# A change to a kernel

A Trainium2 kernel in raw Bass. Each change is traced through the code before it is run; then its result is given, and at the end why.

## The inputs

From the reference program:

~~~python
kernel_name = 'mk_gnn_preln_d4_gnn_r32_9c6296'
~~~

The reference program's inputs, by name, type and shape:

~~~text
x: float32 [3125, 128]
src: int32 [50000]
dst: int32 [50000]
edge_attr_16: float32 [50000, 16]
edge_attr_4: float32 [50000, 4]
edge_attr_8: float32 [50000, 8]
node_type_4: int32 [3125]
L1_gnn_W1: float32 [160, 128]
L1_gnn_b1: float32 [128]
L1_gnn_W2: float32 [128, 128]
L1_gnn_b2: float32 [128]
L2_gnn_W_l: float32 [128, 128]
L2_gnn_b_l: float32 [128]
L2_gnn_W_r: float32 [128, 128]
L2_gnn_b_r: float32 [128]
L2_gnn_att: float32 [4, 32]
L2_gnn_bias: float32 [128]
L3_gnn_W_up_s: float32 [32, 32]
L3_gnn_W_up_v: float32 [32, 32]
L3_gnn_W_r1: float32 [8, 8]
L3_gnn_W_r2: float32 [8, 128]
L3_gnn_W_dn_s: float32 [64, 64]
L3_gnn_W_dn_v: float32 [64, 32]
L3_gnn_W_sk_s: float32 [4, 32, 64]
L3_gnn_W_sk_v: float32 [4, 32, 32]
~~~

## The kernel

This version passes the check below. Parts that the changes do not touch are left out, as marked.

~~~python
from contextlib import ExitStack
import concourse.bass as bass
from concourse import mybir
F32 = mybir.dt.float32
BF16 = mybir.dt.bfloat16
I32 = mybir.dt.int32
F32R = mybir.dt.float32r
ALU = mybir.AluOpType
ACT = mybir.ActivationFunctionType
AX = mybir.AxisListType.X
P = 128
NODES, D = 3125, 128
EDGES = 50000
NBLK = -(-NODES // P)
NPAD = NBLK * P
NT = -(-EDGES // P)
NV = NT + NBLK - 1
VB = 5
NB = NV // VB
DEPTH = 3
SB = 4
NS = -(-NV // SB)
CHUNKS = 5
CB = NBLK // CHUNKS
PEEL = 5
LAST = ((NB - 1) % DEPTH, (NB - 1) // DEPTH)
VG = -(-NV // P)
VW = VG * P
HEADS, C = 4, 32
# ... lines 30 to 45 left out
SUBW = 16
SUBS = NPAD // SUBW
PER_BLK = P // SUBW
SPAN = 32
SLOTS = SUBS + -(-NT // SPAN) - 1
OVER = SLOTS - SUBS
# ... lines 52 to 63 stand in the diff
HW = D + 2
SA = 17
GRP = 7
# ... lines 67 to 71 left out
RG = -(-NV // VPG)
ROWS_RING = 5
GROUPS = ((0, 0, 64), (0, 64, 128), (1, 0, 64), (1, 64, 128), (2, 0, 64), (2, 64, 96), (2, 96, 128), (3, 0, NV - 3 * P))
# ... lines 75 to 81 stand in the diff
    with ctx:
        def sb(name, shape, dt=F32):
            return ctx.enter_context(nc.sbuf_tensor(name, shape, dt))
# ... lines 85 to 104 left out
        HB = place("HB", [P, NBLK * HW])
        H = HB[:, 0:NBLK * D].rearrange("p (b d) -> p b d", b=NBLK)
# ... lines 107 to 112 left out
        AT = place("AT", [P, ROWS, NV + 1])
        EI = place("EI", [P, 5, VW])
# ... lines 115 to 118 left out
        OH = place("OH", [P, DEPTH, VB, P])
        dst_rows = place("dst_rows", [P, VG, 3, P])
        invalid_neg = place("invalid_neg", [P, VG, P])
        begins = place("begins", [P, 4 * NT + 600])
        low_sums = sb("low_sums", [P, 2, HW])
        sum_words = low_sums[0:1, 0, 0:NS].bitcast(I32)
        node_of_row = sb("node_of_row", [P, OBLK, NBLK])
        jumps = sb("jumps", [P, OVER])
        src_idx = sb("src_idx", [P, NV + 1], I32)
        gather_idx = sb("gather_idx", [P, DEPTH, VB], I32)
        block_words = sb("block_words", [1, NB], I32)
# ... lines 130 to 134 left out
        zeros_b = sb("zeros_b", [P, KEYS], BF16)
        stv = sb("stv", [P, 8, GA])
        stvi = sb("stvi", [P, GA], I32)
        bv = sb("bv", [P, GA])
        small = sb("small", [P, 8, NBLK])
# ... lines 140 to 144 left out
        means = sb("means", [P, NBLK, 32])
# ... lines 146 to 148 left out
        rowi = begins[0:1, 0:2 * NT + 600].bitcast(I32)
        rowf = begins[0:1, 2 * NT + 600:4 * NT + 600]
# ... lines 151 to 159 left out
        PS = ctx.enter_context(nc.psum_tensor("PS", [P, 8, 512], F32))
        PSF = PS[:, :, :].rearrange("p a b -> p (a b)")
        def view(t, offset, dims, parts=P, dt=None):
            t, at = t if isinstance(t, tuple) else (t, 0)
            width = 1
            for n in t.shape[1:]:
                width *= n
            return bass.AP(t, offset + at, [[width, parts]] + [list(d) for d in dims])
        def adj(slot):
            return lambda c, m: exact((RX, slot * ABLK + c * m), [[1, m]])
# ... lines 170 to 172 left out
        H0 = view(HB, 0, [[HW, NBLK], [1, HW]])
# ... lines 174 to 176 left out
        assert HIGH0_AT + NPAD <= 7680 and (NBLK - IN_AT) * D + OBLK * 2 * HW <= 4 * NT + 600
        def high(p, c):
            return (AT, PART1_AT + c * D) if p else (SCR, HIGH0_AT + c * D)
        def low(p, c):
            if p == 0:
                return HB, c * HW
            return (AT, PART1_AT + (NBLK + c) * D) if c < IN_AT else (begins, (c - IN_AT) * D)
        def over_sums(j):
            return begins, (NBLK - IN_AT) * D + j * 2 * HW
        def sel_tile(m):
            return EI, m % SEL_RING * P
        def exact(at, dims, parts=P):
            tensor, offset = at
            name = [n for n, u in (("HB", HB), ("RX", RX), ("SCR", SCR), ("AT", AT), ("EI", EI), ("G", G), ("begins", begins)) if u is tensor][0]
            return bass.AP(ALL_R, SIZES[name][0] + offset, [[ALL_W, parts]] + [list(d) for d in dims])
        def both(p, c, w):
            first, second = (high(p, c), low(p, c)) if p else (low(p, c), high(p, c))
            gap = exact(second, [[1, 1]]).offset - exact(first, [[1, 1]]).offset
# ... lines 195 to 197 left out
        scratch = zeros_b[:, 0:2 * D].bitcast(F32)
        KS = view(OH, 0, [[NVA + 1, 2], [1, NVA + 1]])
        WORD_AT = RING * ABLK
# ... lines 201 to 209 stand in the diff
        assert all((m * 171 >> 12) == m // (RING * PER_BLK) for m in range(SUBS))
        def wide(at, n):
            return exact((RX, 0), [[WIDE, NBLK], [1, 64 * SUBW]])[:, :, bass.ds(at, n)]
# ... lines 213 to 216 left out
            return view(G, g * 2 * P, [[1, 2 * P]])
        def key_hot(v):
            r = v % HOTS
# ... lines 220 to 227 stand in the diff
            nodes = list(range(NBLK)) if i % 2 else list(range(NBLK - 1, -1, -1))
            for b in list(range(NBLK, SBLK)) + nodes:
                n = len(STEPS)
# ... lines 231 to 238 left out
                slot = holds.index(b)
                used[slot] = n
                STEPS.append((i, b, slot, fetch, last))
        N_STEP = len(STEPS)
        ROWS_OF = [P if b < SBLK - 1 else SLOTS * SUBW - b * P for b in range(SBLK)]
        stored = lambda r: len(range(r, SBLK, RING))
        SPREAD = FULL - FIRST
        BATCH_OF = [list(range(NB * (n - FIRST) // SPREAD, NB * (n + 1 - FIRST) // SPREAD)) if FIRST <= n < FULL else [] for n in range(N_STEP)]
        assert sum(BATCH_OF, []) == list(range(NB))
# ... lines 248 to 258 left out
        assert 2 * NSRC + LA <= 1280
# ... lines 260 to 274 left out
        def fill_copy(f):
            g, j = FILLS[f]
            n = 1 if j == 1 else 4
            if j < 2:
                w = P
                dst = view(EI, 4 * j * VW + g * P, [[VW, n], [1, w]])
# ... lines 281 to 330 left out
        SIZE = [min(SB, NV - SB * j) for j in range(NS)]
# ... lines 332 to 378 left out
        def skip_sum(b):
            return view(AT, (SH + 4) * (NV + 1) + b * OUTW, [[1, OUTW]]) if b < KEPT else view(HB, (b - KEPT) * OUTW, [[1, OUTW]])
        assert KEPT * OUTW <= (ROWS - SH - 4) * (NV + 1)
        def bc(ap_tensor, offset, dims, parts=P):
            return view(ap_tensor, offset, dims, parts)
        S = {}
        def s(name):
            if name not in S:
                S[name] = sem(name)
            return S[name]
        block = ctx.enter_context(nc.Block())
        def batches(eng, body):
            for k in range(NB):
                body(k, k % DEPTH, k // DEPTH)
        uses = lambda p: (NB - 1 - p) // DEPTH + 1
# ... lines 394 to 399 left out
        def gate(eng):
            eng.sem_inc(s("gates_passed"))
# ... lines 402 to 412 left out
        def _(sp):
# ... lines 414 to 420 left out
            sp.dma_start(rowi[:, 2 * NT:2 * NT + VW], block_of_visit.rearrange("g v -> (g v)").rearrange("(o n) -> o n", o=1)).then_inc(s("blocks_in"), 16)
# ... lines 422 to 429 left out
                             view(RX, 20 * P + g * P // 2, [[1, P // 2]]).bitcast(mybir.dt.int16)).then_inc(s("near_stored"), 16)
            for g in range(2, VG):
                store_radial_rows(g)
# ... lines 433 to 439 stand in the diff
            for r in range(RING):
                sp.wait_ge(s(f"block_moved{r}"), 16 * stored(r))
            sp.wait_ge(s("vectors_moved"), 16)
            for n, (i, b, slot, fetch, last) in enumerate(STEPS):
# ... lines 444 to 446 left out
                if fetch:
                    sp.wait_ge(s("block_summed"), last + 1)
                    m = NBLK * ROWS_OF[b]
                    sp.dma_start(exact((RX, slot * ABLK), [[1, m]]).bitcast(F32), adjacency[b][:, 0:m]).then_inc(s(f"block_moved{slot}"), 16)
# ... lines 451 to 457 left out
            sp.wait_ge(s("attrs_summed"), NB)
            sp.dma_start(view(AT, SPECIES_AT + NPAD + SPECIES * OUTW, [[1, VW]], 1).bitcast(I32),
                         block_of_visit.rearrange("g v -> (g v)").rearrange("(o n) -> o n", o=1)).then_inc(s("blocks_in"), 16)
            for i in range(2):
# ... lines 462 to 466 left out
                if i == 0:
                    sp.wait_ge(s("attrs_summed"), NB)
# ... lines 469 to 474 left out
                    for k in range(NS + DEPTH):
# ... lines 476 to 480 left out
                        if k >= DEPTH:
                            n = k - DEPTH
                            slot, w = n % ROWS_RING, SIZE[n] * D
                            sp.wait_ge(s(f"score_gathered{slot}"), 16 * SB * (n // ROWS_RING) + 16 * SIZE[n])
                            sp.dma_start(gathered_rows[:, n * SB * D:n * SB * D + w], score_rows(slot).rearrange("p a b -> p (a b)")[:, 0:w]).then_inc(s(f"rows_stored{slot}"), 16)
# ... lines 486 to 496 left out
                if i == 1:
                    def load_hidden(k, p, m):
                        if late(k, DEPTH):
                            sp.wait_ge(s("conv_weights_made"), k - DEPTH + 1)
                        sp.dma_start(bc(SCR, CH_AT + p * P, [[1, P]], 8 * VB),
                                     radial_hidden[bass.ds(k * 8 * VB, 8 * VB), :]).then_inc(s(f"hidden_back{p}"), 16)
# ... lines 503 to 511 left out
        def _(pool):
# ... lines 513 to 515 left out
            pool.iota(stvi[:], pattern=[[P, GA]], base=0, channel_multiplier=1).then_inc(s("constants_made"), 1)
# ... lines 517 to 519 left out
            pool.memset(AT[:, 16:17, :], 1.0).then_inc(s("constants_made"), 1)
            pool.iota(iota_h[:, 0:NSRC], pattern=[[1, NSRC]], base=1, channel_multiplier=0).then_inc(s("constants_made"), 1)
            pool.iota(iota_h[:, NSRC:NSRC + P], pattern=[[1, P]], base=0, channel_multiplier=0).then_inc(s("constants_made"), 1)
            pool.memset(zeros_b[:], 0.0).then_inc(s("constants_made"), 1)
# ... lines 524 to 529 stand in the diff
                pool.indirect_dma_start(built_ids(g), None, edge_ids, at).then_inc(s("built_ids_in"), 16)
            pool.wait_ge(s("tiles_found"), 1)
            for g in range(VG):
                at = bass.IndirectOffsetOnAxis(ap=tvi[:, g:g + 1], axis=0)
                pool.indirect_dma_start(id_rows(g), None, edge_ids, at).then_inc(s("ids_in"), 16)
            for g in range(VG):
                at = bass.IndirectOffsetOnAxis(ap=tvi[:, g:g + 1], axis=0)
                if g >= 2:
# ... lines 538 to 543 stand in the diff
            for k in range(NS):
                i, m = k % ROWS_RING, k // ROWS_RING
                if k >= ROWS_RING:
                    pool.wait_ge(s("z_read"), k - ROWS_RING + 1)
                    pool.wait_ge(s(f"rows_stored{i}"), 16 * m)
                for q in range(SIZE[k]):
                    v = SB * k + q
                    pool.indirect_dma_start(score_rows(i)[:, q], None, tables[0],
                                            bass.IndirectOffsetOnAxis(ap=src_idx[:, v:v + 1], axis=0)).then_inc(s(f"score_gathered{i}"), 16)
            pool.wait_ge(s("species_loaded"), 32)
            pool.tensor_copy(view(AT, SPECIES_AT, [[1, NPAD]]), view(AT, SPECIES_AT, [[1, NPAD]]).bitcast(I32)).then_inc(s("species_ready"), 1)
            for i, name in ((1, "conv"),):
                pool.wait_ge(s("table_written"), written(i + 1))
                def gather(k, p, m):
# ... lines 558 to 562 left out
                    for q in range(VB):
                        pool.indirect_dma_start(G[:, p, q, :], None, tables[i],
                                                bass.IndirectOffsetOnAxis(ap=gather_idx[:, p, q:q + 1], axis=0)
# ... lines 566 to 568 left out
        def _(act):
            load_all(act)
            def deviation(n):
                act.wait_ge(s("var_ready"), n + 1)
                act.activation(small[:, 4, :], small[:, 3, :], ACT.Sqrt).then_inc(s("std_ready"), 1)
            def norm_part(n):
# ... lines 575 to 578 left out
                for b in range(4 * ACT_GROUPS):
                    ins = act.activation(to[:, b, :], X[:, b, :], ACT.Relu, bias=small[:, 2, b:b + 1], scale=small[:, 5, b:b + 1])
                    if b % 4 == 3:
                        ins.then_inc(s("normed_act"), 1)
            def copy_idx(name, k, p, m):
# ... lines 584 to 586 left out
                act.copy(gather_idx[:, p, :], src_idx[:, bass.ds(VB * k, VB)]).then_inc(s(f"{name}_idx_ready"), 1)
            def copy_fills(first, last):
                for f in range(first, last):
                    act.wait_ge(s("fill_turned"), f + 1)
                    dst, src = fill_copy(f)
                    act.copy(dst, src).then_inc(s("fill_copied_act"), 1)
            act.wait_ge(s("constants_made"), 11)
            copy_fills(0, KINDS_AT)
            for g in range(GA):
                w = min(P, NVA + 1 - g * P)
                act.wait_ge(s("keys_turned"), g + 1)
                act.copy(KS[:, :, g * P:g * P + w], PS[:, key_bank(g), 0:2 * P].rearrange("p (j v) -> p j v", j=2)[:, :, 0:w]).then_inc(s("keys_copied"), 1)
            copy_fills(KINDS_AT, LAST_ATTRS)
# ... lines 600 to 608 stand in the diff
                act.wait_ge(s("means_turned"), g + 1)
                act.copy(view(SCR, g * 512, [[1, w]], 32), PS[0:32, 4 + g % 2, 0:w]).then_inc(s("mt_ready"), 1)
            def copy_picked(g):
                act.wait_ge(s("mt_ready"), 7 + g)
                act.wait_ge(s("src_means_picked"), g + 2)
                act.copy(view(SCR, g * NSRC, [[1, NSRC]], 16), PS[0:16, 6 + g % 2, 0:NSRC]).then_inc(s("mt_ready"), 1)
            def dst_hot(k):
# ... lines 616 to 618 left out
                act.copy(attr_parts(p)[:, :, 0:16], view(AT, VB * k, [[1, VB], [NV + 1, 16]]))
                for q in range(VB):
                    ins = act.activation(OHD(p)[:, q], iota[:], ACT.Abs, bias=view(EI, 3 * VW + VB * k + q, [[1, 1]]), scale=-1.0)
                ins = act.activation(hot_src(p, VB - 1), iota_h[:, 0:NSRC], ACT.Abs, bias=view(EI, 2 * VW + VB * k + VB - 1, [[1, 1]]), scale=-1.0)
# ... lines 623 to 626 left out
            def copy_low(n):
                i, b = STEPS[n][0:2]
                w = HW if i == 0 else D
# ... lines 630 to 632 left out
                act.copy(low_sums[0:ROWS_OF[b], n % 2, 0:w], PS[0:ROWS_OF[b], n % 2, 0:w]).then_inc(s("low_copied"), 1)
            def select_over(n):
                i, b = STEPS[n][0:2]
                u = n - OBLK * (i + 1)
                if u >= 2:
                    act.wait_ge(s("block_summed"), (u - 2) // NBLK * SBLK + OBLK + (u - 2) % NBLK + 1)
                for j in range(OBLK):
                    tile = view(sel_tile(OBLK * u + j), 0, [[1, P]])
                    act.activation(tile, iota[:], ACT.Abs, bias=node_of_row[:, j, b:b + 1], scale=-1.0).then_inc(s("sel_made"), 1)
                    act.wait_ge(s("sel_made"), 2 * (OBLK * u + j) + 1)
                    act.activation(exact(sel_tile(OBLK * u + j), [[1, P]]), tile, ACT.Relu, bias=1.0, scale=-1.0).then_inc(s("sel_made"), 1)
            act.wait_ge(s("near_stored"), 16 * VG)
            for j in range(SLOTS // 2):
                word = act.value_load(pair_words[0:1, j:j + 1], min_val=0, max_val=(RING * PER_BLK + OVER) << 16)
                act.wait_ge(s("visit_built"), (word & 1023) + 1)
                b = 2 * j // PER_BLK
                if 2 * j % PER_BLK == 0 and RING <= b < NBLK:
                    act.wait_ge(s(f"block_moved{b % RING}"), 16 * (b // RING))
                for q in range(2):
# ... lines 652 to 660 stand in the diff
                    if STEPS[n + 1][1] < NBLK:
                        select_over(n + 1)
                    if n + 1 == FIRST:
# ... lines 664 to 682 left out
            def sum_one_hot(j):
# ... lines 684 to 687 left out
                for q in range(n):
                    ins = act.activation(hot[:, q], iota[:], ACT.Abs, bias=view(EI, 3 * VW + v + q, [[1, 1]]), scale=-1.0)
# ... lines 690 to 695 left out
                act.copy(view(*padded(j), [[PAD, n], [HEADS, 2], [1, HEADS]]), view(HT, v * HEADS, [[HEADS, n], [MS_AT, 2], [1, HEADS]]))
# ... lines 697 to 731 left out
            def weights_and_hot(k, p):
                act.wait_ge(s("conv_weights_made"), k + 1)
                act.copy(bc(SCR, W_AT + p * VB * P, [[1, VB * P]]), bc(PS, 5 * 512, [[1, VB * P]])).then_inc(s("conv_weights"), 1)
# ... lines 735 to 764 left out
        def _(dve):
            steps = [0]
            def done(ins):
                steps[0] += 1
                ins.then_inc(s("dve_step"), 1)
                dve.wait_ge(s("dve_step"), steps[0])
# ... lines 771 to 778 left out
            def norm(n):
# ... lines 780 to 788 left out
                dve.tensor_scalar(small[:, 3, :], mean_var[:, :, 1], LN_EPS, None, ALU.add).then_inc(s("var_ready"), 1)
                dve.wait_ge(s("std_ready"), n + 1)
                done(dve.reciprocal(small[:, 5, :], small[:, 4, :]))
                dve.scalar_tensor_tensor(small[:, 2, :], mean_var[:, :, 0], -1.0, small[:, 5, :], ALU.mult, ALU.mult).then_inc(s("norm_scales"), 1)
# ... lines 793 to 820 left out
            cmp = view(HB, 0, [[NT, GA + 2], [1, NT]])
            crossed = view(HB, 2820, [[OVER, 2], [1, OVER]])
            begun = view(HB, 2860, [[OVER, 2], [1, OVER]])
            per_part = lambda i, n, w: view(stv, i * GA, [[1, n], [0, w]])
            done(dve.tensor_tensor(jumps[:], view(PS, 3 * 512 + SPAN - 1, [[SPAN, OVER]]), iota[:, 1:1 + OVER], ALU.add))
            dve.tensor_tensor(begun, view(jumps, 0, [[0, 2], [1, OVER]]), view(bv, 0, [[1, 2], [0, OVER]]), ALU.is_equal)
            done(dve.tensor_tensor(crossed, view(jumps, 0, [[0, 2], [1, OVER]]), view(bv, 0, [[1, 2], [0, OVER]]), ALU.is_le))
            dve.tensor_reduce(stv[:, 6, 0:2], begun, AX, ALU.add)
            done(dve.tensor_reduce(stv[:, 1, 0:2], crossed, AX, ALU.add))
            dve.tensor_tensor(cmp[:, 0:GA], view(PS, 2 * 512, [[0, GA], [1, NT]]), view(bv, 0, [[1, GA], [0, NT]]), ALU.is_lt)
            done(dve.tensor_tensor(stv[:, 2, 0:2], bv[:, 0:2], stv[:, 1, 0:2], ALU.subtract))
# ... lines 832 to 835 left out
            done(dve.scalar_tensor_tensor(turn, turn, -float(RING * PER_BLK), stv[:, 2, 0:2], ALU.mult, ALU.add))
            done(dve.tensor_tensor(stv[:, 3, 0:2], stv[:, 1, 0:2], turn, ALU.subtract))
            done(dve.tensor_scalar(stv[:, 3, 0:2], stv[:, 3, 0:2], float(RING * PER_BLK - 1), None, ALU.add))
            done(dve.tensor_tensor(stv[:, 6, 0:2], stv[:, 6, 0:2], stv[:, 3, 0:2], ALU.mult))
            done(dve.tensor_tensor(stv[:, 6, 0:2], stv[:, 6, 0:2], turn, ALU.add))
            done(dve.tensor_tensor(cmp[:, GA:GA + 2], view(PS, 3 * 512, [[0, 2], [1, NT]]), per_part(2, 2, NT), ALU.is_le))
            done(dve.tensor_scalar(stv[:, 1, 0:2], stv[:, 1, 0:2], float(SPAN), float(SPAN), ALU.mult, ALU.add))
            done(dve.tensor_tensor(stv[:, 1, 0:2], stv[:, 1, 0:2], stv[:, 2, 0:2], ALU.add))
            dve.tensor_reduce(view(stv, 0, [[1, GA]]), cmp[:, 0:GA], AX, ALU.add)
            done(dve.tensor_reduce(stv[:, 4, 0:2], cmp[:, GA:GA + 2], AX, ALU.add))
# ... lines 846 to 848 left out
            done(dve.tensor_tensor(stv[:, 3, :], bv[:], stv[:, 0, :], ALU.subtract))
            done(dve.tensor_scalar(stv[:, 3, :], stv[:, 3, :], float(SUBS - 1), None, ALU.min))
# ... lines 851 to 853 left out
            done(dve.tensor_scalar(stv[:, 4, :].bitcast(I32), stvi[:], SPAN.bit_length() - 1, None, ALU.arith_shift_right))
            done(dve.tensor_copy(stv[:, 4, :], stv[:, 4, :].bitcast(I32)))
            done(dve.tensor_tensor(stv[:, 4, :], stv[:, 4, :], stv[:, 3, :], ALU.add))
            dve.tensor_scalar(stv[:, 2, 0:2], stv[:, 2, 0:2], float(NVA), None, ALU.min).then_inc(s("merge_found"), 1)
# ... lines 858 to 863 left out
            done(dve.tensor_tensor(tv[:, 3, :], tv[:, 0, :], tv[:, 2, :], ALU.subtract))
            done(dve.tensor_scalar(tv[:, 4, :], tv[:, 3, :], float(NBLK - 1), None, ALU.min))
            dve.tensor_scalar(tv[:, 5, :], tv[:, 4, :], -float(P), None, ALU.mult).then_inc(s("blocks_ready"), 1)
# ... lines 867 to 883 stand in the diff
            key_word = lambda i: view(HB, i * GA * P, [[P, GA], [1, P]])
            dve.tensor_scalar(key_word(0).bitcast(I32), ids_of(0), 3, SUBW * 32 - SUBW, ALU.logical_shift_right, ALU.bitwise_and)
            dve.tensor_scalar(key_word(1).bitcast(I32), ids_of(1), SUBW - 1, None, ALU.bitwise_and)
            done(dve.tensor_scalar(key_word(2).bitcast(I32), ids_of(1), 4, None, ALU.logical_shift_right))
            done(dve.tensor_tensor(key_word(0).bitcast(I32), key_word(0).bitcast(I32), key_word(1).bitcast(I32), ALU.bitwise_or))
            dve.tensor_scalar(key_word(1).bitcast(I32), ids_of(0), P - 1, None, ALU.bitwise_and)
# ... lines 890 to 892 left out
            for g in range(GA):
                dve.scalar_tensor_tensor(key_rows(g)[:, 0:P], view(HB, (2 * GA + g) * P, [[1, P]]), stv[:, 3, g:g + 1], view(HB, g * P, [[1, P]]),
                                         ALU.is_equal, ALU.mult).then_inc(s("keys_ready"), 1)
            dve.wait_ge(s("keys_ready"), GA)
            dve.wait_ge(s("blocks_in"), 16)
            B0 = 2 * NT
            done(dve.tensor_copy(block_words[:], view(begins, B0, [[VB, NB]], 1).bitcast(I32)))
            for q in range(1, VB):
                done(dve.tensor_scalar(rowi[:, 0:NB], view(begins, B0 + q, [[VB, NB]], 1).bitcast(I32), 5 * q, None, ALU.logical_shift_left))
                done(dve.tensor_tensor(block_words[:], block_words[:], rowi[:, 0:NB], ALU.bitwise_or))
# ... lines 903 to 906 left out
            kind_word = lambda i: view(HB, i * VG * P, [[P, VG], [1, P]])
# ... lines 908 to 922 left out
            dve.tensor_scalar(st[1], vc, 64.0, None, ALU.add)
            dve.tensor_scalar(invalid_neg[:], vb, 1.0, BIG, ALU.subtract, ALU.mult)
            done(dve.tensor_tensor(va, id_part(1), id_part(2), ALU.not_equal))
# ... lines 926 to 931 stand in the diff
            dve.wait_ge(s("constants_made"), 8)
            def one_hot(dst, kind, k):
                return dve.tensor_tensor(dst, view(iota, 0, [[0, VB], [1, P]]), view(EI, kind * VW + VB * k, [[1, VB], [0, P]]), ALU.is_equal)
            dve.wait_ge(s("constants_made"), 10)
            dve.wait_ge(s("keys_copied"), GA)
            for i in range(2):
                dve.wait_ge(s(f"radial_rows_stored{i}"), 32)
            for v in range(NVA):
                if v >= HOTS:
                    dve.wait_ge(s("visit_built"), v - HOTS + 1)
                dve.tensor_scalar(src_hot(v), iota_h[:, NSRC:NSRC + P], KS[:, 1, v:v + 1], None, ALU.is_equal)
                dve.tensor_scalar(key_hot(v), iota_h[:, 0:KEYS], KS[:, 0, v:v + 1], None, ALU.is_equal).then_inc(s("visit_hot"), 1)
            dve.wait_ge(s("normed_act"), ACT_GROUPS)
            sixteenth, rest, over_rows = stv[:, 7, 0:2], stv[:, 5, 1:2], stv[:, 6, 0:2]
            over_sub = view(SCR, HIGH0_AT, [[1, OVER]])
            in_slot = view(SCR, HIGH0_AT + 16, [[OVER, 2], [1, OVER]])
            done(dve.tensor_tensor(over_sub, jumps[:], iota[:, 1:1 + OVER], ALU.subtract))
            done(dve.tensor_scalar(rest, stv[:, 5, 0:1], -float(SUBW), bv[:, 0:1], ALU.mult, ALU.add))
            done(dve.tensor_scalar(sixteenth, iota[:, 0:2], float(PER_BLK), stv[:, 5, 0:1], ALU.mult, ALU.add))
            done(dve.tensor_tensor(in_slot, view(iota, 0, [[0, 2], [1, OVER]]), per_part(7, 2, OVER), ALU.is_equal))
            done(dve.tensor_tensor(in_slot, in_slot, view(SCR, HIGH0_AT, [[0, 2], [1, OVER]]), ALU.mult))
            done(dve.tensor_reduce(over_rows, in_slot, AX, ALU.add))
            done(dve.tensor_scalar(over_rows, over_rows, float(SUBW), rest, ALU.mult, ALU.add))
            for j in range(OBLK):
                done(dve.tensor_scalar(node_of_row[:, j], iota[:, 0:NBLK], -float(P), over_rows[:, j:j + 1], ALU.mult, ALU.add))
            high0, low0 = exact((SCR, HIGH0_AT), [[D, NBLK], [1, D]]), exact((HB, 0), [[HW, NBLK], [1, D]])
            dve.memset(exact((SCR, HIGH0_AT + NBLK * D), [[1, 2]]).bitcast(F32), 0.0)
            dve.memset(exact((HB, D), [[HW, NBLK], [1, HW - D]]).bitcast(F32), 1.0)
            for j in range(OBLK):
                dve.memset(exact(over_sums(j), [[1, 2 * HW]]).bitcast(F32), 0.0)
            dve.tensor_copy(high0, H0[:, :, 0:D])
# ... lines 963 to 969 stand in the diff
            def attr_batch(k):
                p = k % 2
                if k >= 2:
# ... lines 973 to 980 left out
                def src_hot_of(q):
                    return dve.tensor_scalar(hot_src(p, q), iota_h[:, 0:NSRC], view(EI, 2 * VW + VB * k + q, [[1, 1]]), None, ALU.is_equal)
                dve.tensor_tensor(view(G, GROUP_AT, [[GRP, VB], [1, GRP]]), view(iota, 0, [[0, VB], [1, GRP]]),
                                  view(EI, VW + VB * k, [[1, VB], [0, GRP]]), ALU.is_equal)
                split = mark(dve.tensor_scalar(half(HIGH_AT).bitcast(I32), attrs(SA).bitcast(I32), 12, 12, ALU.logical_shift_right,
                                               ALU.logical_shift_left))
                src_hot_of(0)
                dve.wait_ge(s("dve_step"), split)
                split = mark(dve.tensor_tensor(half(LOW_AT), attrs(SA), half(HIGH_AT), ALU.subtract))
                dve.tensor_tensor(into(0), member, by_group(HIGH_AT), ALU.mult)
                dve.wait_ge(s("dst_hot"), 2 * k + 1)
                left_made = mark(dve.tensor_tensor(left, attrs(16), part16(0), ALU.subtract))
# ... lines 993 to 997 left out
                left_made = mark(dve.tensor_tensor(left, left, part16(1), ALU.subtract))
# ... lines 999 to 1002 left out
            def split_sums(n):
                i, b = STEPS[n][0:2]
                w = HW if i == 0 else D
# ... lines 1006 to 1009 left out
                if i == 0:
                    dve.tensor_copy(exact((tensor, at + D), [[1, HW - D]], m), lower[:, D:HW])
# ... lines 1012 to 1014 left out
                dve.tensor_tensor(exact((tensor, at + w), [[1, D]], m), scratch[0:m], exact((tensor, at), [[1, D]], m).bitcast(F32),
                                  ALU.subtract).then_inc(s("over_split"), 1)
                dve.wait_ge(s("over_split"), OBLK * i + b - NBLK + 1)
            def update_node(n):
                i, b = STEPS[n][0:2]
                w = HW if i == 0 else D
                u = n - OBLK * (i + 1)
# ... lines 1022 to 1036 left out
                if i < LAYERS - 1:
                    added = mark(added)
                    dve.wait_ge(s("dve_step"), split)
                    dve.tensor_tensor(exact(low(1 - p, b), [[1, D]]), scratch, part(high(1 - p, b)), ALU.subtract).then_inc(s("block_updated"), 1)
# ... lines 1041 to 1046 left out
            def attr_means():
                dve.wait_ge(s("attrs_summed"), NB)
# ... lines 1049 to 1057 left out
                dve.tensor_tensor(means[:, :, 16:32], means[:, :, 16:32], view(inv_deg, NBLK, [[1, NBLK], [0, 16]]), ALU.mult).then_inc(s("means_ready"), 1)
# ... lines 1059 to 1098 left out
            for g in range(7):
# ... lines 1100 to 1103 left out
                if (4 * g + w) // CB > 4 * g // CB:
                    dve.wait_ge(s("xl_copied"), g + 1)
                    dve.memset(small[:, 6, :], 0.0).then_inc(s("table_ready"), 1)
# ... lines 1107 to 1114 left out
            def hot_by_dst(k):
# ... lines 1116 to 1119 left out
                dve.tensor_scalar(view(OH, k % DEPTH * VB * P, [[1, w]]), near(k % DEPTH)[:, 0:w], tv[:, 0, 0:1], None, ALU.is_equal).then_inc(s("z_hot"), 1)
# ... lines 1121 to 1181 left out
            def pack_words():
# ... lines 1183 to 1185 left out
                shifted = view(AT, at + VW, [[1, NS]], 1).bitcast(I32)
# ... lines 1187 to 1191 left out
                dve.memset(small[:, 6, :], 0.0).then_inc(s("sum_words_made"), 1)
            def scan_visits(i):
                g, p0, p1 = GROUPS[i]
                n = p1 - p0
                masked = rows_of(HB, p0, n, 0, [[P, HEADS], [1, P]])
                flat = lambda t, at, step=1: rows_of(t, p0, n, at + (HEADS * P - 1 if step < 0 else 0), [[step, HEADS * P]])
# ... lines 1198 to 1204 left out
                dve.tensor_copy(rows_of(HT, p0, n, END_AT + 4, [[1, 4]]), rows_of(HB, p0, n, SUF_AT, [[P, 4]])).then_inc(s("to_turn"), 1)
# ... lines 1206 to 1225 left out
            def take_carries(i):
# ... lines 1227 to 1237 left out
                dve.memset(small[:, 6, :], 0.0).then_inc(s("to_turn"), 1)
# ... lines 1239 to 1248 left out
            def place_maxima(i):
                g, p0, p1 = GROUPS[i]
                n, v0 = p1 - p0, STARTS[i]
                if i:
# ... lines 1253 to 1255 left out
                    dve.tensor_tensor(dif, view(PS, Z_PS + 12, [[1, HEADS]]), dif, ALU.subtract).then_inc(s("turned_read"), 1)
                    dve.wait_ge(s("turned_read"), 5 * i + 5)
                    dve.tensor_scalar(arg, dif, view(AT, KEEP_AT + i, [[1, 1]]), None, ALU.mult).then_inc(s("maxima_placed"), 1)
                else:
                    dve.sem_inc(s("turned_read"))
                m = view(HT, MS_AT + v0 * HEADS, [[HEADS, n], [1, HEADS]])
                dve.tensor_tensor(m, m, view(EI, 4 * VW + v0, [[1, n], [0, HEADS]]), ALU.mult).then_inc(s("maxima_placed"), 1)
            def rescale(i):
# ... lines 1264 to 1274 left out
                dve.tensor_tensor(both[:, HEADS:8], both[:, HEADS:8], view(AT, ARG_AT, [[1, HEADS]]), ALU.subtract).then_inc(s("rescaled"), 1)
# ... lines 1276 to 1309 left out
            dve.tensor_tensor(old, old, node_max[:], ALU.subtract).then_inc(s("self_below_max"), 1)
# ... lines 1311 to 1334 left out
            for g in range(7):
# ... lines 1336 to 1339 left out
                if (4 * g + w // P) // CB > 4 * g // CB:
                    dve.wait_ge(s("up_copied"), g // 2 + 1)
                    dve.wait_ge(s("up_copied_act"), (g + 1) // 2)
                    dve.memset(small[:, 6, g:g + 1], 0.0).then_inc(s("table_ready"), 1)
# ... lines 1344 to 1408 left out
            dve.memset(small[:, 7, :], 0.0).then_inc(s("messages_summed"), 1)
            for b in range(NBLK):
                dve.wait_ge(s("update_made"), b + 1)
                dve.scalar_tensor_tensor(view(SCR, b * OUTW, [[1, OUTW]]), PS[:, 4 + b % 4, 0:OUTW], 0.5 * 32.0 ** -0.5, skip_sum(b), ALU.mult, ALU.add).then_inc(s("update_copied"), 1)
                if b + 1 in [b1 for b0, b1 in END_PARTS]:
                    dve.wait_ge(s("update_copied"), b + 1)
                    dve.memset(small[:, 7, :], 0.0).then_inc(s("update_ready"), 1)
# ... lines 1416 to 1427 left out
        def _(pe):
# ... lines 1429 to 1448 left out
            for g in range(GA):
# ... lines 1450 to 1458 left out
            def turn_fills(first, last):
                for f in range(first, last):
# ... lines 1461 to 1463 left out
                    if f == KINDS_AT:
                        pe.wait_ge(s("kinds_ready"), 1)
                        pe.wait_ge(s("keys_copied"), GA)
# ... lines 1467 to 1478 left out
            pe.wait_ge(s("words_made"), 1)
            for g in range(GA):
                pe.wait_ge(s("keys_ready"), g + 1)
                if g >= 4:
                    pe.wait_ge(s("keys_copied"), g - 3)
                for j in range(2):
# ... lines 1485 to 1498 stand in the diff
                word = pe.value_load(block_words[0:1, k:k + 1])
                pe.wait_ge(s("attrs_hot"), k + 1)
                pe.wait_ge(s("dst_hot"), 2 * k + 2)
                for q in range(VB):
                    for j in range(PARTS_L):
                        pe.matmul(PS[0:LA, 2, 0:NSRC], grouped(p, j)[:, q * LA:(q + 1) * LA], hot_src(p, q),
                                  start=False, stop=False, skip_group_check=True)
                for q in range(VB):
                    b = (word >> (5 * q)) & 31
                    ins = pe.matmul(PSF[:, bass.ds(b * DSLOT + 4 * 512, 48)], OHD(p)[:, q], attr_parts(p)[:, q],
                                    start=False, stop=False, skip_group_check=True)
                ins.then_inc(s("attrs_summed"), 1)
            def turn_means(g):
# ... lines 1512 to 1514 left out
                for b in range(w):
                    ins = pe.transpose(PS[0:32, 4 + g % 2, b * P:(b + 1) * P], means[:, 4 * g + b, :], ident[:])
                ins.then_inc(s("means_turned"), 1)
            def pick_means(g):
                if g == 0:
                    pe.wait_ge(s("means_ready"), 3)
                if g >= 2:
# ... lines 1522 to 1528 stand in the diff
                    pe.wait_ge(s(f"block_moved{slot}"), 16 * (stored(slot) + fetch))
                if n >= 2:
                    pe.wait_ge(s("sums_split"), n - 1)
                w = HW if i == 0 else D
# ... lines 1533 to 1535 left out
                for j, c in enumerate(order):
                    if i and n % SBLK == 0 and j in (0, NBLK - 2):
                        pe.wait_ge(s("block_updated"), NBLK * i - (2 if j == 0 else 0))
                    ins = pe.matmul(PS[0:m, n % 2, 0:2 * w], (adj(slot) if slot is not None else first_adj(b))(c, m), both(i % 2, c, w), start=j == 0, stop=j == NBLK - 1 and not node)
                if node:
                    u = n - OBLK * (i + 1)
                    pe.wait_ge(s("over_split"), OBLK * (i + 1))
                    pe.wait_ge(s("sel_made"), 2 * OBLK * (u + 1))
                    for j in range(OBLK):
                        ins = pe.matmul(PS[:, n % 2, 0:2 * w], exact(sel_tile(OBLK * u + j), [[1, P]]), exact(over_sums(j), [[1, 2 * w]]),
                                        start=False, stop=j == OBLK - 1)
# ... lines 1547 to 1797 left out
~~~

## The check

Each version is built for the chip and then run in the instruction-level simulator with its race detector on. The run must end, and the outputs must be finite and agree with the reference within bounds. A version can fail by a data race, a semaphore race, a deadlock, NaN or inf, wrong values, a read of memory that it has not written, or a refusal by the build. The simulator fills memory that was never written with NaN and refuses most reads of bytes that still belong to an earlier tile.

## Change 1, to the kernel above

~~~diff
--- before.py
+++ after.py
@@ -52,12 +52,12 @@
 SBLK = -(-SLOTS // PER_BLK)
 OBLK = SBLK - NBLK
 NVA = NT + SUBS - 1
-AV = 7
+AV = 6
 AB = -(-NVA // AV)
 GA = -(-(NVA + 1) // P)
 KEYS = NBLK * SUBW
 BANKS = 8
-ROOM_BIT = 3 * AV
+OPEN = BANKS // 2
 HOTS = 20
 RING = 3
 ABLK = NBLK * P
@@ -75,7 +75,7 @@
 DSLOT = 64
 assert CB * CHUNKS == NBLK
 assert GRP * NSRC >= NODES and all((s * 73 + 36) >> 11 == s * SUBW // NSRC for s in range(SUBS))
-assert NB * VB == NV and (NB - PEEL) % DEPTH == 0 and AV <= BANKS - 1 and AB * AV < GA * P and SLOTS % 2 == 0 and NVA == NT + SUBS - 1 and SPAN * P <= 4096 and SUBS % PER_BLK == 0 and OBLK == 2 and OVER < P
+assert NB * VB == NV and (NB - PEEL) % DEPTH == 0 and AV + 2 <= BANKS and AB * AV < GA * P and SLOTS % 2 == 0 and NVA == NT + SUBS - 1 and SPAN * P <= 4096 and SUBS % PER_BLK == 0 and OBLK == 2 and OVER < P
 def gnn_program(nc, x, edge_ids, last_dst, edge_attrs, species, w1a, w1b, b1, w2, row_params, wlr, wup,
                 wr1, wr2, wdn_a, wdn_b, wsk, out):
     ctx = ExitStack()
@@ -201,9 +201,19 @@
         sub_of_tile = HB[0:1, 0:NT]
         last_of_tile = HB[0:1, NT:2 * NT]
         pair_words = AT[0:1, 17, 0:SLOTS // 2].bitcast(I32)
-        BANK_W = AV + 1
-        bank_words = begins[0:1, 2 * NT + 602:2 * NT + 602 + AB * BANK_W].bitcast(I32)
-        assert 2 * NT + 602 + AB * BANK_W <= 4 * NT + 600 and (HOTS - 16) * KEYS // 2 <= 2 * NT + 602 and BANK_W % 4 == 0
+        BANK_W = 8
+        WORDS_AT = 2 * NT + VW + 2
+        SLOT_AT, STEP_AT = 1200, 2400
+        begin_words = begins[0:1, WORDS_AT:WORDS_AT + AB * BANK_W].bitcast(I32)
+        add_words = means[0:1].rearrange("p a b -> p (a b)")[:, 0:AB * BANK_W].bitcast(I32)
+        assert WORDS_AT + AB * BANK_W <= 4 * NT + 600 and (HOTS - 16) * KEYS // 2 <= WORDS_AT and AV < BANK_W
+        assert AB * BANK_W <= NBLK * 32 and STEP_AT + AB * AV <= NBLK * HW and 2 * (NVA + 1) + AB * AV <= DEPTH * VB * P
+        def by_visit(t, offset):
+            return view(t, offset, [[BANK_W, AB], [1, AV]], 1).bitcast(I32)
+        def flat(t, offset):
+            return view(t, offset, [[AV, AB], [1, AV]], 1).bitcast(I32)
+        begin_at, add_at = by_visit(begins, WORDS_AT), by_visit(means, 0)
+        opens, span = flat(HB, STEP_AT), flat(OH, 2 * (NVA + 1))
         WIDE = (RING * PER_BLK + OVER) * SUBW
         KEY_AT = 22 * (NV + 1)
         assert NBLK * WIDE <= SIZES["RX"][1] + NPAD + 1280 and ROWS * (NV + 1) - KEY_AT >= 16 * KEYS // 2
@@ -220,8 +230,6 @@
             return view(*((AT, KEY_AT + r * KEYS // 2) if r < 16 else (begins, (r - 16) * KEYS // 2)), [[1, KEYS // 2]]).bitcast(BF16)
         def src_hot(v):
             return view(G, v % HOTS * P // 2, [[1, P // 2]]).bitcast(BF16)
-        def banks(pair):
-            return view(PS, pair % (BANKS // 2) * 1024, [[512, 2], [1, KEYS]])
         STEPS = []
         holds, used = [None] * RING, [-1] * RING
         for i in range(LAYERS):
@@ -433,7 +441,7 @@
             sp.wait_ge(s("fill_copied_act"), N_FILL)
             sp.dma_start(vector_rows, view(AT, (SH + 1) * (NV + 1), [[1, 3 * (NV + 1)]])).then_inc(s("vectors_moved"), 16)
             for b in range(SBLK):
-                sp.wait_ge(s("pair_copied"), min(PER_BLK * (b + 1) + OVER, SLOTS) // 2)
+                sp.wait_ge(s("pair_copied"), OPEN + min(PER_BLK * (b + 1) + OVER, SLOTS) // 2)
                 at = b % RING * P if b < NBLK else (RING + b - NBLK) * P
                 m = ROWS_OF[b]
                 sp.dma_start(adjacency[b][:, 0:NBLK * m].rearrange("p (c n) -> p c n", c=NBLK), wide(at, m).bitcast(F32)).then_inc(s(f"block_moved{b % RING}"), 16)
@@ -524,6 +532,17 @@
             pool.wait_ge(s("constants_made"), 6)
             pool.affine_select(out=ident[:], in_=ident[:], compare_op=ALU.not_equal, fill=1.0, base=0,
                                pattern=[[-1, P]], channel_multiplier=1).then_inc(s("constants_made"), 1)
+            def place_banks():
+                pool.wait_ge(s("words_made"), 1)
+                pool.memset(HB[0:1, STEP_AT:STEP_AT + 1].bitcast(I32), 1)
+                pool.tensor_tensor(HB[0:1, STEP_AT + 1:STEP_AT + AB * AV].bitcast(I32), HB[0:1, SLOT_AT + 1:SLOT_AT + AB * AV].bitcast(I32),
+                                   HB[0:1, SLOT_AT:SLOT_AT + AB * AV - 1].bitcast(I32), ALU.subtract)
+                pool.tensor_tensor(span, begin_at, add_at, ALU.subtract).then_inc(s("banks_paired"), 1)
+                pool.wait_ge(s("banks_paired"), 1)
+                pool.tensor_tensor(span, span, opens, ALU.mult).then_inc(s("banks_paired"), 1)
+                pool.wait_ge(s("banks_paired"), 2)
+                pool.tensor_tensor(add_at, add_at, span, ALU.add)
+                pool.tensor_tensor(begin_at, begin_at, span, ALU.subtract).then_inc(s("banks_paired"), 1)
             pool.wait_ge(s("pairs_found"), 1)
             for g in range(GA):
                 at = bass.IndirectOffsetOnAxis(ap=stvi[:, g:g + 1], axis=0)
@@ -538,6 +557,8 @@
                     pool.wait_ge(s("fill_turned"), 5 * (g - 1))
                     pool.wait_ge(s(f"radial_rows_stored{g % 2}"), 16 * (g // 2))
                 pool.indirect_dma_start(view(SCR, (g % 2) * N_ATTR * P, [[1, N_ATTR * P]]), None, edge_attrs, at).then_inc(s(f"attrs_in{g % 2}"), 16)
+                if g == 1:
+                    place_banks()
             pool.memset(wr1_s[:], 0.0).then_inc(s("radial_zeroed"), 1)
             pool.wait_ge(s("idx_made"), 1)
             pool.wait_ge(s("table_written"), written(1))
@@ -600,9 +621,8 @@
             deviation(0)
             copy_fills(LAST_ATTRS, N_FILL)
             act.wait_ge(s("fill_copied_act"), N_FILL)
-            zeros2 = view(zeros_b, 0, [[0, 2], [1, KEYS]])
-            for j in range(BANKS // 2):
-                act.copy(banks(j), zeros2).then_inc(s("banks_zeroed"), 2)
+            for j in range(OPEN):
+                act.sem_inc(s("pair_copied"))
             norm_part(0)
             def copy_means(g):
                 w = min(4, NBLK - 4 * g) * P
@@ -652,9 +672,6 @@
                     to = wide(((word >> (10 + 6 * q)) & 63) << 4, SUBW)
                     ins = act.copy(to, view(PS, (2 * j + q) % BANKS * 512, [[SUBW, NBLK], [1, SUBW]]))
                 ins.then_inc(s("pair_copied"), 1)
-                if j < (SLOTS - BANKS) // 2:
-                    act.wait_ge(s("pair_copied"), j + 1)
-                    act.copy(banks(j), zeros2).then_inc(s("banks_zeroed"), 2)
             act.wait_ge(s("sage_ready"), 1)
             for n in range(N_STEP):
                 if n + 1 < N_STEP:
@@ -867,17 +884,17 @@
             dve.wait_ge(s("blocks_in_psum"), 1)
             dve.tensor_copy(vrow[:, 0:P], PS[0:4, 1, 0:P]).then_inc(s("blocks_turned"), 1)
             dve.wait_ge(s("merge_turned"), 1)
-            subs, some = HB[0:1, 1200:1200 + AB * AV].bitcast(I32), HB[0:1, 1800:1800 + AB].bitcast(I32)
+            subs = HB[0:1, SLOT_AT:SLOT_AT + AB * AV].bitcast(I32)
             dve.tensor_copy(subs[:, 0:4 * P], PS[0:1, 3, 0:4 * P])
             done(dve.tensor_copy(subs[:, 4 * P:AB * AV], PS[0:1, 1, 3 * P:3 * P + AB * AV - 4 * P]))
             places = HB[0:1, 2000:2000 + SLOTS // 2]
             done(dve.tensor_scalar(places, view(PS, 2 * 512, [[2, SLOTS // 2]], 1), 1024.0, -1.0, ALU.mult, ALU.add))
             done(dve.scalar_tensor_tensor(places, view(PS, 2 * 512 + 1, [[2, SLOTS // 2]], 1), 65536.0, places, ALU.mult, ALU.add))
             dve.tensor_tensor(pair_words, view(PS, 512 + P + 1, [[2, SLOTS // 2]], 1), places, ALU.add)
-            addresses = view(begins, 2 * NT + 602, [[BANK_W, AB], [1, AV]], 1).bitcast(I32)
-            done(dve.tensor_scalar(addresses, subs.rearrange("o (k q) -> o k q", q=AV), BANKS - 1, 9, ALU.bitwise_and, ALU.logical_shift_left))
-            done(dve.tensor_scalar(view(begins, 2 * NT + 602 + AV, [[BANK_W, AB]], 1).bitcast(I32), view(HB, 1200 + AV - 1, [[AV, AB]], 1).bitcast(I32), 1, None, ALU.add))
-            dve.memset(small[:, 7, :], 0.0).then_inc(s("words_made"), 1)
+            done(dve.tensor_scalar(add_at, flat(HB, SLOT_AT), BANKS - 1, 9, ALU.bitwise_and, ALU.logical_shift_left))
+            done(dve.tensor_scalar(begin_at, add_at, 512, None, ALU.add))
+            dve.tensor_scalar(begin_at, begin_at, (BANKS - 1) * 512, None, ALU.bitwise_and)
+            dve.tensor_scalar(view(begins, WORDS_AT + AV, [[BANK_W, AB]], 1).bitcast(I32), view(HB, SLOT_AT + AV - 1, [[AV, AB]], 1).bitcast(I32), 3, None, ALU.add).then_inc(s("words_made"), 1)
             dve.wait_ge(s("built_ids_in"), 16 * GA)
             ids_of = lambda i: view(RX, IDS_AT + i * P, [[3 * P, GA], [1, P]]).bitcast(I32)
             keys_of = lambda i: view(G, i * P, [[2 * P, GA], [1, P]])
@@ -926,6 +943,7 @@
             dve.tensor_tensor(st[4], va, vb, ALU.mult).then_inc(s("kinds_ready"), 1)
             dve.wait_ge(s("kinds_ready"), 1)
             dve.wait_ge(s("x_loaded"), 32)
+            dve.wait_ge(s("banks_paired"), 3)
             norm(0)
             dve.wait_ge(s("fill_copied_act"), N_FILL)
             dve.tensor_copy(src_idx[:], EI[:, 0, 0:NV + 1]).then_inc(s("idx_made"), 1)
@@ -963,7 +981,7 @@
             done(dve.tensor_tensor(X[:], X[:], H0[:, :, 0:D], ALU.add))
             done(dve.tensor_tensor(low0, H0[:, :, 0:D], high0.bitcast(F32), ALU.subtract))
             dve.memset(small[:, 7, :], 0.0).then_inc(s("sage_ready"), 1)
-            dve.wait_ge(s("pair_copied"), SLOTS // 2)
+            dve.wait_ge(s("pair_copied"), OPEN + SLOTS // 2)
             dve.memset(PS[:, 2, :], 0.0)
             dve.memset(PS[:, 4:8, :], 0.0).then_inc(s("sums_zeroed"), 1)
             dve.wait_ge(s("visit_built"), NVA)
@@ -1485,14 +1503,17 @@
                     ins = pe.transpose(PS[:, key_bank(g), j * P:(j + 1) * P], key_rows(g)[:, j * P:(j + 1) * P], ident[:])
                 ins.then_inc(s("keys_turned"), 1)
             turn_fills(KINDS_AT, N_FILL)
+            pe.wait_ge(s("banks_paired"), 3)
             for k in range(AB):
-                _, words = nc.values_load_multi_w_load_instructions(bank_words[0:1, k * BANK_W:(k + 1) * BANK_W], engines=[mybir.EngineType.PE], min_val=0, max_val=(BANKS - 1) * 512,
-                                                                    skip_runtime_bounds_check_because="a masked and shifted bank number, or the count of a slot")
-                pe.wait_ge(s("banks_zeroed"), words[AV] & 255)
+                begin_w, add_w = (nc.values_load_multi_w_load_instructions(words[0:1, k * BANK_W:(k + 1) * BANK_W], engines=[mybir.EngineType.PE], min_val=0, max_val=(BANKS - 1) * 512,
+                                                                           skip_runtime_bounds_check_because="a masked and shifted bank number, or the count of a slot")[1]
+                                  for words in (begin_words, add_words))
+                pe.wait_ge(s("pair_copied"), (begin_w[AV] >> 1) & 127)
                 for q in range(min(AV, NVA - AV * k)):
                     v = AV * k + q
                     pe.wait_ge(s("visit_hot"), v + 1)
-                    pe.matmul(PSF[:, bass.ds(words[q], KEYS)], src_hot(v), key_hot(v), start=False, stop=False,
+                    pe.matmul(PSF[:, bass.ds(begin_w[q], KEYS)], src_hot(v), key_hot(v), start=True, stop=False, skip_group_check=True)
+                    pe.matmul(PSF[:, bass.ds(add_w[q], KEYS)], src_hot(v), key_hot(v), start=False, stop=False,
                               skip_group_check=True).then_inc(s("visit_built"), 1)
             def attr_sums(k):
                 p = k % 2
@@ -1522,7 +1543,7 @@
                     pe.wait_ge(s("mt_ready"), 7 + g - 1)
                 pe.matmul(PS[0:16, 6 + g % 2, 0:NSRC], ident[0:LA, g * SA:g * SA + 16], view(SUMS, 0, [[1, NSRC]], LA),
                           start=True, stop=True).then_inc(s("src_means_picked"), 1)
-            pe.wait_ge(s("pair_copied"), SLOTS // 2)
+            pe.wait_ge(s("pair_copied"), OPEN + SLOTS // 2)
             pe.wait_ge(s("sage_ready"), 1)
             for n, (i, b, slot, fetch, last) in enumerate(STEPS):
                 if fetch:
~~~

### Trace

1. Hunks in order.
 - Constants: AV 7→6, OPEN = 4 replaces ROOM_BIT; the assert wants AV + 2 <= BANKS.
 - Views: begin_words in begins, add_words in means, opens in HB at 2400, span in OH at 1182; `banks(pair)` goes.
 - SP: the pair_copied threshold gains OPEN.
 - Pool: `place_banks()` is called at g == 1 of the attribute gathers, with semaphore banks_paired.
 - Act: the bank zeroing goes and is replaced by four `sem_inc` on pair_copied.
 - DVE: slots at HB 1200, both bank tables, the count word at slot + 3, a wait for banks_paired 3 before `norm(0)`, and a new pair_copied count.
 - PE: a wait for banks_paired 3, two tables loaded, two matmuls per visit, and a new pair_copied count.

2. Sizes. NBLK = 25, NT = 391, SUBS = 200, NVA = 590, AB = 99, AB*AV = 594, GA = 5, KEYS = 400, SLOTS = 200 + 13 - 1 = 212. AB*BANK_W = 792 <= 800 in means. WORDS_AT = 782 + 512 + 2 = 1296 and ends at 2088 <= 2164. STEP_AT + 594 = 2994 <= 3250. OH: 1182 + 594 = 1776 <= 1920. 594 < 640. All asserts hold.

3. Does the swap give each slot its own start? For slot s, add = (s & 7) << 9 and begin = (add + 512) & 3584. opens is slot[v] - slot[v-1], with 1 for v = 0. With opens = 0 the start=True product goes as waste to the bank of s + 1, and the second matmul accumulates in the bank of s. With opens = 1 the tables swap: start lands in the bank of s and the waste lands in s + 1. Slot 7 not opening: add 3584, begin 0. The Trainium skill's page "PSUM — Partial Sum Buffer" says a first_mm clears the whole bank's bits on the written quadrants and overwrites; s and s + 1 lie in different banks, so no other sum is damaged. KEYS = 400 fits in 512. The waste is overwritten when s + 1 opens. Values close.

4. Is bank s + 1 free when waste lands there? It held slot s - 7, in pair (s-7)//2, whose copy brings pair_copied to 4 + (s-7)//2 + 1. The wait is for (s+3) >> 1. At s = 6: 4, nothing needed. At s = 7: 5 against 5. At s = 8: 5 against 5. At s = 9: 6 against 6. At s = 211: 107 against 107, inside the 127 mask. Exact.

5. Can that wait deadlock? A batch of six whose last slot is s starts no lower than s - 5 if slots step by at most one (slot = sub + tile // 32, and each visit advances one of the two). The pair waited for ends at s - 6 at most. Its visits lie in earlier batches, so the act copy can run. The initial four come from act after `copy_fills`, where the zeroing stood. No cycle.

6. Do the four Act increments falsify counts? SP, DVE and PE all add OPEN. The DVE memset of PS bank 2 waits for 4 + 106 = 110. Consistent.

7. DVE table building. `done(... add_at ...)` and `done(... begin_at, add_at, 512 ...)` wait before the masking op reads begin_at. The final op increments words_made; the masking op ahead of it is on the same FIFO engine. Operands are small integers, exact in fp32.

8. Pool operands: all SBUF, all on partition 0. The Trainium skill's page "GPSIMD Engine Reference" warns that different Q7 cores are not ordered between Pool instructions; partition 0 belongs to one core only, and the chained span ops also wait on banks_paired 1 and 2. PE waits for 3. Legal and ordered inside Pool.

9. Table reads on PE take all 8 words of a row, while add_words columns 6 and 7 have no printed writer in means, and begin_words column 7 none in this hunk. Those words are never used as addresses. Earlier contents of means and begins sit in omitted lines, so this remains an open minor risk.

10. Who else uses the bytes that Pool reads? Pool reads `HB[0:1, SLOT_AT + 1:SLOT_AT + AB * AV]` and the same range one word lower, columns 1200 to 1793 on partition 0. In the old code `subs` at 1200 was read only by DVE, in its own order. Now the reader is another engine, after only `pool.wait_ge(s("words_made"), 1)`.

11. What does DVE do after words_made? `dve.wait_ge(s("built_ids_in"), 16 * GA)`, then `key_word = lambda i: view(HB, i * GA * P, ...)` on all 128 partitions: key_word(0) is columns 0-639, key_word(1) 640-1279, key_word(2) 1280-1919. It writes key_word(1) and key_word(2). These cover 1200-1279 and 1280-1793, exactly the slots Pool reads.

12. Does built_ids_in order them? Those five DMAs are issued by Pool before the tiles_found wait, the id gathers and two attribute gathers; `place_banks()` comes afterwards. Their completion can precede Pool's slot read and says nothing about it. The only DVE wait for banks_paired stands before `norm(0)`, long after the key words. No line is omitted between words_made and the key_word writes. The question stays open: no edge exists from Pool's read to DVE's write.

13. Same for opens: columns 2400-2993 are written and read by Pool, while kind_word(i), with a 512 stride in HB, reaches them if i is 4 or 5. Those lines are left out; the certain overlap is step 12's.

14. Weighing. Bank rotation, waits and arithmetic hold. The unordered pair, Pool reading HB[0, 1200:1794] against DVE writing key_word(1) and key_word(2), exists on every schedule as a missing edge, and a race detector is expected to report it before any value could go wrong. Unwritten table words rank below it. The forecast is a data race.

Verdict before the run: it fails with a data race (chance of passing: 6 in 100).

### Result

The version failed with a data race.

~~~text
RaceCondition: Single-core race (core 0)
WRITE(HB) without proper synchronization with prior op READ(HB) which is DVE instruction #67, but this WRITE is only synchronized with DVE instructions through #65.
Prior Instruction I-13069 : DVE TensorScalarPtr out=[dt.int32@begins_set+1302:[[2164, 1], [8, 99]]] in=[dt.int32@HB_set+1205:[[3250, 1], [6, 99]], 3] op0=AluOpType.add reverse0=False op1=AluOpType.bypass reverse1=False apply_transpose=False is_tensor_scalar_addr=False is_scalar_tensor_tensor=False is_tensor_tensor_scan=False negate_second_output=False  update:S[words_made]++1
Current Instruction I-13072 : DVE TensorScalarPtr out=[dt.int32@HB_set+640:[[3250, 128], [1, 640]]] in=[dt.int32@RX_set+3668:[[10056, 128], [384, 5], [1, 128]], 15] op0=AluOpType.bitwise_and reverse0=False op1=AluOpType.bypass reverse1=False apply_transpose=False is_tensor_scalar_addr=False is_scalar_tensor_tensor=False is_tensor_tensor_scan=False negate_second_output=False 
~~~

## Trying a fix

The message pairs two DVE instructions. I-13069, #67, is the count-word add: it reads HB from 1205 in steps of 6, 99 times, to 1793. I-13072 writes key_word(1), HB 640-1279, on all partitions. They share 1205-1277 on partition 0. The change put the `words_made` increment on that add and dropped the `done` around it, so DVE's last own wait covers #65, `begin_at`; `built_ids_in` says nothing of #67. Queue order is no completion. Steps 10-12 name a different, equally real pair: Pool reads slots 1200-1793, which key_word(1) and key_word(2) overwrite. A wait for `words_made` would cure only the first. Waiting for `banks_paired` 3 before the key words orders both, since Pool waited for `words_made`; it also precedes kind words that may reach `opens`.

~~~diff
--- before.py
+++ after.py
@@ -897,4 +897,5 @@
             dve.tensor_scalar(view(begins, WORDS_AT + AV, [[BANK_W, AB]], 1).bitcast(I32), view(HB, SLOT_AT + AV - 1, [[AV, AB]], 1).bitcast(I32), 3, None, ALU.add).then_inc(s("words_made"), 1)
             dve.wait_ge(s("built_ids_in"), 16 * GA)
+            dve.wait_ge(s("banks_paired"), 3)
             ids_of = lambda i: view(RX, IDS_AT + i * P, [[3 * P, GA], [1, P]]).bitcast(I32)
             keys_of = lambda i: view(G, i * P, [[2 * P, GA], [1, P]])
@@ -944,5 +945,4 @@
             dve.wait_ge(s("kinds_ready"), 1)
             dve.wait_ge(s("x_loaded"), 32)
-            dve.wait_ge(s("banks_paired"), 3)
             norm(0)
             dve.wait_ge(s("fill_copied_act"), N_FILL)
~~~

The moved wait carries #67 and every Pool access to HB before the first key word. Its risk is a cycle: Pool reaches `place_banks` only after `tiles_found`, whose increment is not printed; it likely precedes `blocks_ready`, so DVE has passed it. The attribute gathers for g 0 and 1 wait for nothing further in the printed lines. The unwritten table columns, loaded by PE but never used as addresses, remain a smaller risk. A pass is more likely than not. Chance of passing: 77 in 100.

The patched version read memory that it had not written, or went out of bounds.

~~~text
RuntimeError: Attempt to read data for sbuf tensor begins (id: 20) accessed memory that's partially uninitialized
~~~

### A second try, on top of the first

The first fault is gone: the race on HB is no longer reported, and a fault that it hid now shows. The message names `begins` but no instruction or column. The reader it fits is PE's load of `begin_words`, 8 words a row from WORDS_AT. The change set AV to 6, so `begin_at` writes columns 0-5 and the count column 6; column 7 (1303, 1311, to 2087) has no printed writer. With AV 7 the count sat in column 7 and filled the row. `add_words` has the same slip: `add_at` leaves columns 6 and 7 of `means` unwritten. Step 9 saw these words and ranked them minor. The repair gives them a value before `words_made`; two zero fills ahead of a `done` do so and keep the load width of 8.

~~~diff
--- before.py
+++ after.py
@@ -892,4 +892,6 @@
             done(dve.scalar_tensor_tensor(places, view(PS, 2 * 512 + 1, [[2, SLOTS // 2]], 1), 65536.0, places, ALU.mult, ALU.add))
             dve.tensor_tensor(pair_words, view(PS, 512 + P + 1, [[2, SLOTS // 2]], 1), places, ALU.add)
+            dve.memset(view(begins, WORDS_AT + AV + 1, [[BANK_W, AB], [1, BANK_W - AV - 1]], 1), 0.0)
+            dve.memset(view(means, AV, [[BANK_W, AB], [1, BANK_W - AV]], 1), 0.0)
             done(dve.tensor_scalar(add_at, flat(HB, SLOT_AT), BANKS - 1, 9, ALU.bitwise_and, ALU.logical_shift_left))
             done(dve.tensor_scalar(begin_at, add_at, 512, None, ALU.add))
~~~

Both rows of 8 are then fully written, and PE's wait for `banks_paired` 3 follows Pool's wait for `words_made`, so the loads come after the fills. The fills end at 2087 in `begins` and 791 in `means`, inside both tensors, and touch no column that Pool changes. What remains is that code behind the loads, the paired matmuls and the new `pair_copied` counts, may not have run yet; recounted they hold, so a pass is likely. Chance of passing: 82 in 100.

The patched version passed the check.

The pass confirms both runs' faults gone in the simulator; the patched version was not run on a chip. The moved wait orders both pairs on HB. The zero fills only give a value to words that PE loads and uses neither as an address nor as a count, so they meet the check's rule and change no result. The fill of `means` was not tested alone, so its need is not shown. DVE's key words, `key_word(0)` included, now wait for all of `place_banks`, an overlap given up. That `tiles_found` precedes the new wait was a guess; the run ended without deadlock.

## Why change 1 failed

Two rules of the check decide the case. From the first message: a compute instruction's write over bytes that an earlier compute instruction read needs a wait or an explicit drain that covers that read, on the same engine too. Before the change `done(...)` around the count op gave that wait, and no other engine read the slots. From the second message: every word that a load takes must have been written, whether or not the word is used. Before the change the count word completed each row of `bank_words`.

On a chip this DVE pair is likely harmless: the ScalarE/VectorE queues are FIFO and the VectorE page's stale measurement is read-after-write; it does not measure this case. Not run. The failing version would still be at risk: Pool reads the slots in `place_banks` while DVE may already have overwritten them, giving wrong bank steps.

The trace in hindsight. Steps 10 to 12 decided it, by a pair other than the one reported. They found the right bytes and the right DVE writer, but named Pool's read as the other side. That Pool fault stands in the failing version; the patched version orders it. Step 14 is false in "a race detector is expected to report it": the report names a read by DVE. Step 7 missed that the count op had lost its `done` and that its HB read needed a wait. The numbers of steps 2, 4, 5 and 11 recount correctly. Step 13 rested on left-out lines; the runs do not settle it. Step 9 found the unwritten words but called them an "open minor risk": the second run failed on `begins`, where column 7 had no printed writer. For `means` its doubt was not tested alone.

To carry over. When a change turns the last `done(...)` before a buffer is reused into a bare increment for another engine, check that the same engine, before its next write over the bytes read, waits for its own read and for the new reader's. When it narrows a table's rows, check that each word still loaded is written.
